# Reordering the start of the pipeline and the drain of the last chunk on the tensor, vector and GpSimd engines

A Trainium2 kernel in raw Bass, reviewed for correctness before it was run.

## The reference

~~~python
import numpy as np
import jax
import jax.numpy as jnp
def _softmax(x, axis=-1):
    return jax.nn.softmax(x, axis=axis)
def _gelu(x):
    return jax.nn.gelu(x, approximate=True)
def _silu(x):
    return jax.nn.silu(x)
def _sigmoid(x):
    return jax.nn.sigmoid(x)
def _layernorm(x, axis=-1, eps=1e-05):
    m = jnp.mean(x, axis=axis, keepdims=True)
    v = jnp.var(x, axis=axis, keepdims=True)
    return (x - m) / jnp.sqrt(v + eps)
def _scatter_add(tgt, idx, src, axis=0):
    return tgt.at[idx].add(src)
def _segment_sum(src, seg, n):
    return jax.ops.segment_sum(src, seg, n)
kernel_name = 'mk_sandwich_d1_jaxref_r8_e66c07'
def setup_inputs(seed: int=0):
    np.random.seed(seed)
    _w = jnp.asarray
    def _L0_attn_setup():
        import math
        import jax, jax.numpy as jnp
        import numpy as np
        DIM = 128
        HID = 256
        QK = 128
        G = 32
        B, N = (4, 512)
        NUM_BUCKETS = 32
        MAX_DIST = 128
        def _rel_pos_bias(rel_emb, g, scale):
            pos = jnp.arange(g)
            rel = pos[None, :] - pos[:, None]
            n = -rel
            nb = NUM_BUCKETS // 2
            ret = (n < 0).astype(jnp.int32) * nb
            n = jnp.abs(n)
            max_exact = nb // 2
            is_small = n < max_exact
            val_large = max_exact + (jnp.log(jnp.maximum(n, 1).astype(jnp.float32) / max_exact) / math.log(MAX_DIST / max_exact) * (nb - max_exact)).astype(jnp.int32)
            val_large = jnp.minimum(val_large, nb - 1)
            bucket = ret + jnp.where(is_small, n, val_large)
            return rel_emb[bucket, 0] * scale
        def _layernorm(x, g, b, eps=1e-05):
            mu = jnp.mean(x, axis=-1, keepdims=True)
            var = jnp.mean((x - mu) ** 2, axis=-1, keepdims=True)
            return (x - mu) * jax.lax.rsqrt(var + eps) * g + b
        key = jax.random.key(seed)
        ks = jax.random.split(key, 8)
        return {'x': jax.random.normal(ks[0], (B, N, DIM), dtype=jnp.float32), 'ln_g': jnp.ones((DIM,), jnp.float32), 'ln_b': jnp.zeros((DIM,), jnp.float32), 'W_h': jax.random.normal(ks[1], (DIM, 2 * HID), jnp.float32) * 0.02, 'b_h': jnp.zeros((2 * HID,), jnp.float32), 'W_qk': jax.random.normal(ks[2], (DIM, QK), jnp.float32) * 0.02, 'b_qk': jnp.zeros((QK,), jnp.float32), 'os_gamma': jax.random.normal(ks[3], (4, QK), jnp.float32) * 0.02, 'os_beta': jnp.zeros((4, QK), jnp.float32), 'rel_emb': jax.random.normal(ks[4], (NUM_BUCKETS, 1), jnp.float32) * 0.02, 'W_out': jax.random.normal(ks[5], (HID, DIM), jnp.float32) * 0.02, 'b_out': jnp.zeros((DIM,), jnp.float32)}
    _L0_attn_in = _L0_attn_setup()
    def _L0_ffn_setup():
        import jax, jax.numpy as jnp
        import numpy as np
        D_IN, D_HID = (128, 512)
        def _ternary(key, shape):
            return jax.random.randint(key, shape, -1, 2).astype(jnp.float32)
        def _tlin(x, w, s):
            return jnp.einsum('bsi,oi->bso', x, w) * s
        key = jax.random.key(seed)
        ks = jax.random.split(key, 12)
        inv = lambda fan: 1.0 / np.sqrt(fan).astype(np.float32)
        return {'x': jax.random.normal(ks[0], (4, 256, D_IN), dtype=jnp.float32), 'w1_w': _ternary(ks[1], (D_HID, D_IN)), 'w1_s': jax.random.uniform(ks[2], (D_HID,), dtype=jnp.float32) * inv(D_IN), 'w2_w': _ternary(ks[3], (D_HID, D_IN)), 'w2_s': jax.random.uniform(ks[4], (D_HID,), dtype=jnp.float32) * inv(D_IN), 'h1_w': _ternary(ks[5], (D_HID, D_HID)), 'h1_s': jax.random.uniform(ks[6], (D_HID,), dtype=jnp.float32) * inv(D_HID), 'h2_w': _ternary(ks[7], (D_HID, D_HID)), 'h2_s': jax.random.uniform(ks[8], (D_HID,), dtype=jnp.float32) * inv(D_HID), 'w3_w': _ternary(ks[9], (D_IN, D_HID)), 'w3_s': jax.random.uniform(ks[10], (D_IN,), dtype=jnp.float32) * inv(D_HID)}
    _L0_ffn_in = _L0_ffn_setup()
    _d = {'L0_attn_x': _L0_attn_in['x'], 'L0_attn_ln_g': _L0_attn_in['ln_g'], 'L0_attn_ln_b': _L0_attn_in['ln_b'], 'L0_attn_W_h': _L0_attn_in['W_h'], 'L0_attn_b_h': _L0_attn_in['b_h'], 'L0_attn_W_qk': _L0_attn_in['W_qk'], 'L0_attn_b_qk': _L0_attn_in['b_qk'], 'L0_attn_os_gamma': _L0_attn_in['os_gamma'], 'L0_attn_os_beta': _L0_attn_in['os_beta'], 'L0_attn_rel_emb': _L0_attn_in['rel_emb'], 'L0_attn_W_out': _L0_attn_in['W_out'], 'L0_attn_b_out': _L0_attn_in['b_out'], 'L0_ffn_w1_w': _L0_ffn_in['w1_w'], 'L0_ffn_w1_s': _L0_ffn_in['w1_s'], 'L0_ffn_w2_w': _L0_ffn_in['w2_w'], 'L0_ffn_w2_s': _L0_ffn_in['w2_s'], 'L0_ffn_h1_w': _L0_ffn_in['h1_w'], 'L0_ffn_h1_s': _L0_ffn_in['h1_s'], 'L0_ffn_h2_w': _L0_ffn_in['h2_w'], 'L0_ffn_h2_s': _L0_ffn_in['h2_s'], 'L0_ffn_w3_w': _L0_ffn_in['w3_w'], 'L0_ffn_w3_s': _L0_ffn_in['w3_s']}
    _x0 = _d['L0_attn_x']
    _d['L0_attn_x'] = jax.random.normal(jax.random.fold_in(jax.random.key(seed), 1), (16, 256, 128), dtype=_x0.dtype)
    del _x0
    return _d
def reference(L0_attn_x, L0_attn_ln_g, L0_attn_ln_b, L0_attn_W_h, L0_attn_b_h, L0_attn_W_qk, L0_attn_b_qk, L0_attn_os_gamma, L0_attn_os_beta, L0_attn_rel_emb, L0_attn_W_out, L0_attn_b_out, L0_ffn_w1_w, L0_ffn_w1_s, L0_ffn_w2_w, L0_ffn_w2_s, L0_ffn_h1_w, L0_ffn_h1_s, L0_ffn_h2_w, L0_ffn_h2_s, L0_ffn_w3_w, L0_ffn_w3_s):
    def _L0_attn_ref(x, ln_g, ln_b, W_h, b_h, W_qk, b_qk, os_gamma, os_beta, rel_emb, W_out, b_out):
        import math
        import jax, jax.numpy as jnp
        import numpy as np
        DIM = 128
        HID = 256
        QK = 128
        G = 32
        B, N = (4, 512)
        NUM_BUCKETS = 32
        MAX_DIST = 128
        def _rel_pos_bias(rel_emb, g, scale):
            pos = jnp.arange(g)
            rel = pos[None, :] - pos[:, None]
            n = -rel
            nb = NUM_BUCKETS // 2
            ret = (n < 0).astype(jnp.int32) * nb
            n = jnp.abs(n)
            max_exact = nb // 2
            is_small = n < max_exact
            val_large = max_exact + (jnp.log(jnp.maximum(n, 1).astype(jnp.float32) / max_exact) / math.log(MAX_DIST / max_exact) * (nb - max_exact)).astype(jnp.int32)
            val_large = jnp.minimum(val_large, nb - 1)
            bucket = ret + jnp.where(is_small, n, val_large)
            return rel_emb[bucket, 0] * scale
        def _layernorm(x, g, b, eps=1e-05):
            mu = jnp.mean(x, axis=-1, keepdims=True)
            var = jnp.mean((x - mu) ** 2, axis=-1, keepdims=True)
            return (x - mu) * jax.lax.rsqrt(var + eps) * g + b
        b, n = (x.shape[0], x.shape[1])
        ng = n // G
        normed = _layernorm(x, ln_g, ln_b)
        hid = jax.nn.silu(normed @ W_h + b_h)
        v, gate = (hid[..., :HID], hid[..., HID:])
        qk = jax.nn.silu(normed @ W_qk + b_qk)
        heads = qk[..., None, :] * os_gamma + os_beta
        quad_q, lin_q, quad_k, lin_k = [heads[..., h, :] for h in range(4)]
        def grp(t):
            return t.reshape(b, ng, G, t.shape[-1])
        quad_q, quad_k, lin_q, lin_k, vg = map(grp, (quad_q, quad_k, lin_q, lin_k, v))
        sim = jnp.einsum('bgid,bgjd->bgij', quad_q, quad_k) / G
        sim = sim + _rel_pos_bias(rel_emb, G, QK ** 0.5)
        attn = jax.nn.relu(sim) ** 2
        quad_out = jnp.einsum('bgij,bgje->bgie', attn, vg)
        lin_kv = jnp.einsum('bgnd,bgne->bde', lin_k, vg) / n
        lin_out = jnp.einsum('bde,bgnd->bgne', lin_kv, lin_q)
        out = (quad_out + lin_out).reshape(b, n, HID)
        out = gate * out
        return out @ W_out + b_out + x
    def _L0_ffn_ref(x, w1_w, w1_s, w2_w, w2_s, h1_w, h1_s, h2_w, h2_s, w3_w, w3_s):
        import jax, jax.numpy as jnp
        import numpy as np
        D_IN, D_HID = (128, 512)
        def _ternary(key, shape):
            return jax.random.randint(key, shape, -1, 2).astype(jnp.float32)
        def _tlin(x, w, s):
            return jnp.einsum('bsi,oi->bso', x, w) * s
        h = jax.nn.silu(_tlin(x, w1_w, w1_s)) * _tlin(x, w2_w, w2_s)
        h = jax.nn.gelu(_tlin(h, h1_w, h1_s), approximate=False)
        h = jax.nn.gelu(_tlin(h, h2_w, h2_s), approximate=False)
        return _tlin(h, w3_w, w3_s)
    x = L0_attn_x
    x = x + _layernorm(_L0_attn_ref(_layernorm(x, axis=-1), L0_attn_ln_g, L0_attn_ln_b, L0_attn_W_h, L0_attn_b_h, L0_attn_W_qk, L0_attn_b_qk, L0_attn_os_gamma, L0_attn_os_beta, L0_attn_rel_emb, L0_attn_W_out, L0_attn_b_out), axis=-1)
    x = x + _layernorm(_L0_ffn_ref(_layernorm(x, axis=-1), L0_ffn_w1_w, L0_ffn_w1_s, L0_ffn_w2_w, L0_ffn_w2_s, L0_ffn_h1_w, L0_ffn_h1_s, L0_ffn_h2_w, L0_ffn_h2_s, L0_ffn_w3_w, L0_ffn_w3_s), axis=-1)
    return x
_drawn_inputs = setup_inputs
def setup_inputs(seed=0):
    import zlib
    import numpy as np
    out = dict(_drawn_inputs(seed))
    spreads = {'L0_attn_ln_g': (1.0, 0.6),
     'L0_attn_ln_b': (0.0, 0.8),
     'L0_attn_b_h': (0.0, 0.8),
     'L0_attn_b_qk': (0.0, 2.0),
     'L0_attn_os_beta': (0.0, 0.8),
     'L0_attn_b_out': (0.0, 0.8)}
    factors = {'L0_attn_W_h': 8.0,
     'L0_attn_W_qk': 8.0,
     'L0_attn_os_gamma': 8.0,
     'L0_attn_rel_emb': 8.0,
     'L0_attn_W_out': 8.0}
    for name, (base, spread) in spreads.items():
        noise = np.random.default_rng([zlib.crc32(name.encode()), seed]).standard_normal(out[name].shape)
        drawn = base * np.exp(spread * noise) if base else spread * noise
        out[name] = jnp.asarray(drawn.astype(out[name].dtype))
    for name, factor in factors.items():
        out[name] = (out[name] * factor).astype(out[name].dtype)
    return out
~~~

## The kernel before

This version deadlocked:

~~~text
DeadlockException: Deadlock detected!
simulate(): machine quiescent with 23 timeline(s) still parked — deadlock:
  core 0 I-1803: parked on SemWait { wait: SyncWait { sync_type: semaphore, id: 182, ant_name: Some("x1t_ps"), wait_mode: sem_ge_imm, wait_value: Some(1), wait_reg: None }, receive_overhead_ns: 8 }
  core 0 I-1805: parked on DeviceAcquire { device: Engine { engine: Activation, component: WAIT_STAGE }, role: OTHER, parts: DeviceParts { mask: 65535, mode: 0 } }
  core 0 I-1807: parked on DeviceAcquire { device: Engine { engine: Activation, component: WAIT_STAGE }, role: OTHER, parts: DeviceParts { mask: 65535, mode: 0 } }
  core 0 I-2134: parked on SemWait { wait: SyncWait { sync_type: semaphore, id: 183, ant_name: Some("x1t_hi_set"), wait_mode: sem_ge_imm, wait_value: Some(1), wait_reg: None }, receive_overhead_ns: 7 }
  core 0 I-2136: parked on DeviceAcquire { device: Engine { engine: DVE, component: WAIT_STAGE }, role: OTHER, parts: DeviceParts { mask: 65535, mode: 0 } }
  core 0 I-2138: parked on DeviceAcquire { device: Engine { engine: DVE, component: WAIT_STAGE }, role: OTHER, parts: DeviceParts { mask: 65535, mode: 0 } }
  core 0 I-2140: parked on DeviceAcquire { device: Engine { engine: DVE, component: WAIT_STAGE }, role: OTHER, parts: DeviceParts { mask: 65535, mode: 0 } }
[cut]
~~~

Parts that the change does not touch are left out, as marked.

~~~python
from contextlib import ExitStack
import numpy as np
import concourse.bass as bass
from concourse import mybir
P = 128
DIM = 128
HID = 256
FFN = 512
TOKENS = 4096
ROW = 256
GROUP = 32
CHUNK = 512
CHUNKS = TOKENS // CHUNK
TILES = CHUNK // P
ROWS = CHUNK // ROW
KF = FFN // P
KH = HID // P
BUCKETS = 32
MAX_DIST = 128
EPS = 1e-5
WARM_UP = 10
MASKED = -1e38
W1, W2, H1, H2, W3 = 0, FFN, 2 * FFN, 2 * FFN + KF * FFN, 2 * FFN + 2 * KF * FFN
FFN_COLS = W3 + KF * DIM
FFN_PIECES = [(W1, H1), (H1, H2), (H2, FFN_COLS)]
WV, WG, WQK, WOUT = 0, HID, 2 * HID, 2 * HID + DIM
ATT_COLS = WOUT + KH * DIM
C_LNG, C_LNB, C_BG, C_BQK, C_GAMMA, C_BETA = 0, 1, 2, 4, 5, 9
C_S1, C_S2, C_SH1, C_SH2, C_S3 = 13, 17, 21, 25, 29
VEC_COLS = 30
QUAD_Q, LIN_Q, QUAD_K, LIN_K = range(4)
WHOLE = (slice(0, CHUNK), range(TILES), 0)
HALVES = [(CHUNKS - 1 + h, (slice(h * ROW, (h + 1) * ROW), range(2 * h, 2 * h + 2), 4 - 4 * h))
# ... lines 34 to 37 left out
ALU = mybir.AluOpType
ACT = mybir.ActivationFunctionType
AX_X = mybir.AxisListType.X
def build(nc, x, att_w, ffn_w, vectors, bias_v, b_out, rel_emb, one_hot, own_keys, identity, out):
    ctx = ExitStack()
    with ctx:
        def sb(name, shape, dt=F32):
            return ctx.enter_context(nc.sbuf_tensor(name, shape, dt))
        def sem(name):
            return ctx.enter_context(nc.semaphore(name))
        att = sb("att", [P, ATT_COLS])
        att_hi = sb("att_hi", [P, WOUT], F32R)
        att_lo = sb("att_lo", [P, WOUT], F32R)
        ffn = sb("ffn", [P, FFN_COLS])
        ffn_hi = sb("ffn_hi", [P, FFN_COLS], F32R)
        ffn_lo = sb("ffn_lo", [P, FFN_COLS], F32R)
# ... lines 54 to 62 left out
        BR = GROUP + 1
# ... lines 64 to 113 left out
        NORMS = ("x0", "x", "att", "x1", "ffn")
# ... lines 115 to 118 left out
        bank = [ctx.enter_context(nc.psum_tensor(f"bank{b}", [P, CHUNK], F32)) for b in range(8)]
        B_LAST, B_V, B_TURN1, B_KV, B_GATE, B_SIM, B_TURN, B_TOK = 0, (1, 2), 3, 5, (4, 5), 4, 6, 7
        B_REL, B_BIAS = (3, 0), 2
        B_LAST_Z, B_Z = 3, 1
# ... lines 123 to 169 left out
        def turn1_bank(i):
            return B_TURN if isinstance(i, int) and i == CHUNKS - 1 else B_TURN1
        block = ctx.enter_context(nc.Block())
        @block.sync
        def _(sp):
# ... lines 175 to 192 left out
            a, b = FFN_PIECES[0]
            sp.dma_start(ffn[:, a:b], ffn_w[:, a:b]).then_inc(ffn_in[0], 16)
            sp.dma_start(att[:, WOUT:ATT_COLS], att_w[:, WOUT:ATT_COLS]).then_inc(out_w_in, 16)
            for p, (a, b) in list(enumerate(FFN_PIECES))[1:]:
                sp.dma_start(ffn[:, a:b], ffn_w[:, a:b]).then_inc(ffn_in[p], 16)
            load_x(2)
            with sp.Fori(1, CHUNKS - 2) as i:
                load_residual(i)
                load_x(i + 2)
                store(i - 1)
            load_residual(CHUNKS - 2)
            store(CHUNKS - 3)
            load_residual(CHUNKS - 1)
            store(CHUNKS - 2)
            for f, (s, tiles, b) in HALVES:
                sp.wait_ge(out_ready, f + 1)
                sp.dma_start(out_chunks[CHUNKS - 1][:, tiles[0]:tiles[-1] + 1, :],
                             y_out[:, tiles[0]:tiles[-1] + 1, :]).then_inc(out_free, 16)
            sp.wait_ge(out_free, 16 * (CHUNKS + 2))
        @block.tensor
        def _(pe):
# ... lines 214 to 281 left out
            def project_out(i):
# ... lines 283 to 288 left out
                last.then_inc(proj_ps, 1)
            def turn_x1_hat(i):
                pe.wait_ge(x1_hat_set, i + 1)
                if isinstance(i, int) and i == CHUNKS - 1:
                    pe.wait_ge(lin_k_set, CHUNKS)
                for t in range(TILES):
                    last = pe.transpose(bank[turn1_bank(i)][:, cols(t)], x1_hat[:, t, :], ident[:, :])
                last.then_inc(x1t_ps, 1)
            def weigh(ps, at, hi, lo, start, stop, with_lo):
                w = slice(at, at + P)
                pe.matmul(ps, ffn_hi[:, w], hi, start=start, stop=False)
                if with_lo:
                    pe.matmul(ps, ffn_lo[:, w], hi, start=False, stop=False)
                return pe.matmul(ps, ffn_hi[:, w], lo, start=False, stop=stop)
            def gated_layer(f, with_lo, part=WHOLE, blocks=range(KF)):
                s, tiles, b0 = part
                for m in blocks:
                    for at, b, done in ((W1, 2 * m % 4, w1_ps), (W2, 2 * m % 4 + 1, w2_ps)):
                        if m >= 2 and at == W1:
                            pe.wait_ge(silu_set, KF * f + m - 1)
                        if m >= 2 and at == W2:
                            pe.wait_ge(h0_set, KF * f + m - 1)
                        weigh(bank[b0 + b][:, s], at + m * P, x1t_hi[:, s], x1t_lo[:, s], True, True,
                              with_lo).then_inc(done, 1)
            def hidden_layer(f, at, hi, lo, hi_set, lo_set, done, blocks, with_lo, part):
                s, tiles, b0 = part
                def product(m, k):
                    return weigh(bank[b0 + m][:, s], at + k * FFN + m * P, hi[:, k, s], lo[:, k, s],
                                 k == 0, k == KF - 1, with_lo)
                early = [m for m in blocks if m < KF - 1]
                for k in range(KF - 1):
                    pe.wait_ge(hi_set, KF * f + k + 1)
                    pe.wait_ge(lo_set, KF * f + k + 1)
                    product(early[0], k)
                for m in early[1:]:
                    for k in range(KF - 1):
                        product(m, k)
                pe.wait_ge(hi_set, KF * f + KF)
                pe.wait_ge(lo_set, KF * f + KF)
                for m in early:
                    product(m, KF - 1).then_inc(done, 1)
                if KF - 1 in blocks:
                    for k in range(KF):
                        last = product(KF - 1, k)
                    last.then_inc(done, 1)
            def first_hidden_layer(f, with_lo, part=WHOLE, blocks=range(KF)):
                pe.wait_ge(silu_set, KF * f + KF)
                pe.wait_ge(h0_set, KF * f + KF - 1)
                hidden_layer(f, H1, h0_hi, h0_lo, h0_hi_set, h0_lo_set, h1_ps, blocks, with_lo, part)
            def second_hidden_layer(f, with_lo, part=WHOLE):
                hidden_layer(f, H2, g1_hi, g1_lo, g1_hi_set, g1_lo_set, h2_ps, range(KF), with_lo, part)
            def last_layer(f, blocks, with_lo, part=WHOLE):
                s, tiles, b0 = part
                for k in blocks:
                    pe.wait_ge(g2_hi_set, KF * f + k + 1)
                    pe.wait_ge(g2_lo_set, KF * f + k + 1)
                    last = weigh(bank[b0 + B_LAST][:, s], W3 + k * DIM, g2_hi[:, k, s], g2_lo[:, k, s],
                                 k == 0, k == KF - 1, with_lo)
                if KF - 1 in blocks:
                    last.then_inc(w3_ps, 1)
            def turn_z(f, tiles, to_bank):
                pe.wait_ge(z_set, f + 1)
                for t in tiles:
                    last = pe.transpose(bank[to_bank][:, cols(t)], z_t[:, cols(t)], ident[:, :])
                last.then_inc(z_tok_ps, 1)
            pe.wait_ge(consts_set, 1)
            for n in range(WARM_UP):
                pe.matmul(bank[0][:, :], h0_hi[:, 0, 0:P], h0_hi[:, 0, :], start=True, stop=True)
            pe.wait_ge(att_in, 16)
            pe.wait_ge(lnb_set, 1)
            pe.matmul(bank[B_BIAS][0:BR, 0:HID], lnb_pair[:, :], att[:, WV:WV + HID],
                      start=True, stop=True).then_inc(bias_ps, 1)
            for k in range(KH + 1):
                last = pe.matmul(bank[B_BIAS][:, HID + k:HID + k + 1], att[:, WG + k * P:WG + (k + 1) * P],
                                 col(C_LNB), start=True, stop=True)
            last.then_inc(bias_ps, 1)
            pe.wait_ge(ident_in, 16)
            turn_x_hat(0)
            pe.wait_ge(rel_in, 48)
            pe.wait_ge(rel_wide_set, 1)
            for n in range(2):
                last = pe.matmul(bank[B_REL[n]][:, :], rel_wide[:, :], hot[:, n * CHUNK:(n + 1) * CHUNK],
                                 start=True, stop=True)
            last.then_inc(rel_ps, 1)
            pe.wait_ge(att_split, 1)
            project_qk(0)
            project_gate(0)
            pe.wait_ge(bias_split, 1)
            pe.wait_ge(gqk_set, 1)
            project_v(0)
            turn_x_hat(1)
            similarities(0)
            pe.wait_ge(xt_lo_set, 2)
            turn_keys(0)
            pe.wait_ge(qk_set, 1)
            project_qk(1, after_projection=False)
            keys_values(0)
            mix(0)
            pe.wait_ge(out_w_in, 16)
            pe.wait_ge(qk_set, 2)
            project_out(0)
            project_v(1)
            turn_keys(1)
            project_gate(1)
            similarities(1)
            keys_values(1)
            mix(1)
            pe.wait_ge(lo_summed, len(FFN_PIECES))
            pe.matmul(bank[0][0:1, 0:len(FFN_PIECES)], ones[:, :], lo_sums[:, :],
                      start=True, stop=True).then_inc(lo_ps, 1)
            turn_x1_hat(0)
            def steps(with_lo):
                def ffn_and_attention(i, ahead):
                    f = i - 1
                    pe.wait_ge(x1t_hi_set, f + 1)
                    pe.wait_ge(x1t_lo_set, f + 1)
                    gated_layer(f, with_lo)
                    project_out(i)
                    first_hidden_layer(f, with_lo)
                    if ahead:
                        turn_x_hat(i + 1)
                    second_hidden_layer(f, with_lo)
                    if ahead:
                        project_qk(i + 1)
                    last_layer(f, range(KF - 1), with_lo)
                    if ahead:
                        project_v(i + 1, range(TILES // 2))
                    else:
                        turn_x1_hat(i)
                    last_layer(f, [KF - 1], with_lo)
                    if ahead:
                        project_v(i + 1, range(TILES // 2, TILES))
                        pe.wait_ge(qk_set, i + 2)
                        turn_z(f, range(TILES), B_TOK)
                        turn_keys(i + 1)
                        project_gate(i + 1)
                        similarities(i + 1)
                        keys_values(i + 1)
                        turn_x1_hat(i)
                        mix(i + 1)
                with pe.Fori(1, CHUNKS - 1) as i:
                    ffn_and_attention(i, True)
                ffn_and_attention(CHUNKS - 1, False)
                (fa, a), (fb, b) = HALVES
                pe.wait_ge(x1t_hi_set, CHUNKS)
                pe.wait_ge(x1t_lo_set, CHUNKS)
                pe.wait_ge(y_att_set, CHUNKS)
                gated_layer(fa, with_lo, a, range(KF // 2))
                turn_z(CHUNKS - 2, range(TILES), B_LAST_Z)
                gated_layer(fa, with_lo, a, range(KF // 2, KF))
                pe.wait_ge(z_hat_set, CHUNKS - 1)
                gated_layer(fb, with_lo, b, range(KF // 2))
                first_hidden_layer(fa, with_lo, a, range(KF // 2))
                gated_layer(fb, with_lo, b, range(KF // 2, KF))
                first_hidden_layer(fa, with_lo, a, range(KF // 2, KF))
                first_hidden_layer(fb, with_lo, b)
                second_hidden_layer(fa, with_lo, a)
                second_hidden_layer(fb, with_lo, b)
                last_layer(fa, range(KF), with_lo, a)
                last_layer(fb, range(KF), with_lo, b)
                for f, (s, tiles, b0) in HALVES:
                    turn_z(f, tiles, b0 + B_Z)
            pe.wait_ge(lo_flag_set, 1)
            has_lo = pe.value_load(lo_flag[0:1, 0:1], min_val=0, max_val=1)
            with pe.If(has_lo):
                steps(True)
            with pe.Else():
                steps(False)
        @block.scalar
        def _(act):
            def activations_qk(i):
                act.wait_ge(qk_ps, i + 1)
                act.activation(qk_t[:, :], bank[B_TOK][:, :], ACT.Silu,
                               bias=bias_gqk[:, KH:KH + 1]).then_inc(qk_set, 1)
            def activations_v(i):
                for n in range(2):
                    act.wait_ge(v_ps, 2 * i + n + 1)
                    act.activation(v_tok[:, 2 * n:2 * n + 2, :].rearrange("p t d -> p (t d)"),
                                   bank[B_V[n]][:, :], ACT.Silu).then_inc(v_set, 1)
            def copy_keys(i):
                act.wait_ge(lin_k_ps, i + 1)
                act.copy(flat(lin_k), bank[B_TURN][:, :]).then_inc(lin_k_set, 1)
            def activations_gate(i):
                for k in range(KH):
                    act.wait_ge(gate_ps, KH * i + k + 1)
                    act.activation(gate_t[:, k, :], bank[B_GATE[k]][:, :], ACT.Silu,
                                   bias=bias_gqk[:, k:k + 1]).then_inc(gate_set, 1)
            def round_x_hat(i):
                act.wait_ge(xt_ps, i + 1)
                act.copy(xt_hi[:, :], bank[B_TURN][:, :]).then_inc(xt_hi_set, 1)
            def scale_kv(i):
                act.wait_ge(kv_ps, i + 1)
                act.mul(flat(lin_kv), bank[B_KV][:, :], 1.0 / ROW).then_inc(kv_set, 1)
            def round_ffn(p):
                a, b = FFN_PIECES[p]
                act.wait_ge(ffn_in[p], 16)
                act.copy(ffn_hi[:, a:b], ffn[:, a:b]).then_inc(ffn_rounded, 1)
            def sum_ffn_low(p):
                a, b = FFN_PIECES[p]
                act.wait_ge(ffn_split, p + 1)
                act.activation(ffn[:, a:b], ffn_lo[:, a:b].bitcast(F32), ACT.Abs,
                               accum_out=lo_sums[:, p:p + 1]).then_inc(lo_summed, 1)
            def round_x1_hat(i):
                act.wait_ge(x1t_ps, i + 1)
                act.copy(x1t_hi[:, :], bank[turn1_bank(i)][:, :]).then_inc(x1t_hi_set, 1)
            def silu_w1(f, part=WHOLE):
                s, tiles, b0 = part
                for m in range(KF):
                    act.wait_ge(w1_ps, KF * f + m + 1)
                    act.activation(silu_t[:, m, s], bank[b0 + 2 * m % 4][:, s], ACT.Silu,
                                   scale=col(C_S1 + m)).then_inc(silu_set, 1)
            def gelus(f, ps_done, scale, hi, hi_set, part=WHOLE):
                s, tiles, b0 = part
                for m in range(KF):
                    act.wait_ge(ps_done, KF * f + m + 1)
                    act.activation(gelu_t[:, m, s], bank[b0 + m][:, s], ACT.Gelu,
                                   scale=col(scale + m))
                    act.activation(hi[:, m, s], bank[b0 + m][:, s], ACT.Gelu,
                                   scale=col(scale + m)).then_inc(hi_set, 1)
            def scale_z(f, part=WHOLE):
                s, tiles, b0 = part
                act.wait_ge(w3_ps, f + 1)
                act.mul(z_t[:, s], bank[b0 + B_LAST][:, s], col(C_S3)).then_inc(z_set, 1)
            act.dma_start(rel[:, :], rel_emb).then_inc(rel_in, 16)
            act.dma_start(hot[:, :], one_hot).then_inc(rel_in, 16)
            act.dma_start(own_key[:, :], own_keys).then_inc(rel_in, 16)
            act.wait_ge(consts_set, 1)
            for row in (0, GROUP):
                act.dma_start(bias_raw[row:row + 1, :], bias_v).then_inc(bias_in, 16)
            act.dma_start(bout[:, :], b_out.partition_broadcast(P)).then_inc(bout_in, 16)
            act.activation(unused[:, :], ones[:, :], ACT.Silu)
            act.wait_ge(att_scaled, 1)
            act.copy(att_hi[:, :], att_g).then_inc(att_rounded, 1)
            round_x_hat(0)
            act.wait_ge(gqk_set, 1)
            activations_qk(0)
            activations_gate(0)
            activations_v(0)
            round_x_hat(1)
            copy_keys(0)
            round_ffn(0)
            act.wait_ge(lin_q_head, 1)
            act.wait_ge(quad_heads, 1)
            activations_qk(1)
            scale_kv(0)
            round_ffn(1)
            round_ffn(2)
            activations_v(1)
            sum_ffn_low(0)
            copy_keys(1)
            activations_gate(1)
            sum_ffn_low(1)
            scale_kv(1)
            round_x1_hat(0)
            sum_ffn_low(2)
            def step(i, ahead):
# ... lines 545 to 556 left out
                round_x1_hat(i)
            with act.Fori(1, CHUNKS - 1) as i:
                step(i, True)
            step(CHUNKS - 1, False)
            scale_z(CHUNKS - 2)
            for f, part in HALVES:
                silu_w1(f, part)
            for f, part in HALVES:
                gelus(f, h1_ps, C_SH1, g1_hi, g1_hi_set, part)
            for f, part in HALVES:
                gelus(f, h2_ps, C_SH2, g2_hi, g2_hi_set, part)
            for f, part in HALVES:
                scale_z(f, part)
        @block.vector
        def _(dve):
            def statistics(name, i, tile_of, tiles=range(TILES)):
# ... lines 573 to 579 left out
                last.then_inc(mv_done[name], 1)
            def normalize(name, to, tile_of, done, root=0, tiles=range(TILES)):
                for t in tiles:
                    last = dve.tensor_scalar(to[:, t, :], tile_of(t), mv[name][:, t, 0:1],
                                             rstd[name][:, root + t:root + t + 1],
                                             ALU.subtract, ALU.mult)
                last.then_inc(done, 1)
# ... lines 587 to 597 left out
            def x_normalize_twice(i):
                name, n, source = x_norm_of(i)
                dve.wait_ge(rstd_done[name], n + 1)
                normalize(name, x_hat, of(source), x_hat_set, root=TILES)
            def x_normalize(i):
                name, n, source = x_norm_of(i)
# ... lines 604 to 652 left out
            def low_x1_hat(i):
                dve.wait_ge(x1t_hi_set, i + 1)
                dve.tensor_tensor(x1t_lo[:, :], bank[turn1_bank(i)][:, :], x1t_hi[:, :].bitcast(F32),
                                  ALU.subtract).then_inc(x1t_lo_set, 1)
            def gated_layer(f, part=WHOLE):
                s, tiles, b0 = part
                def product(m):
# ... lines 660 to 677 left out
            def z_statistics(f, b=B_TOK, tiles=range(TILES)):
                dve.wait_ge(z_tok_ps, f + 1)
                statistics("ffn", f, of_bank(b), tiles)
            def z_normalize(f, b=B_TOK, tiles=range(TILES)):
                dve.wait_ge(rstd_done["ffn"], f + 1)
                normalize("ffn", z_hat, of_bank(b), z_hat_set, tiles=tiles)
            dve.memset(h0_hi[:, 0, :].bitcast(F32), 1.0)
            dve.memset(minus_half[:, :], -0.5)
# ... lines 686 to 690 left out
            x_statistics(0)
            dve.wait_ge(consts_set, 1)
            dve.wait_ge(vec_in, 16)
            for c in (0, GROUP):
                last = dve.tensor_copy(lnb_pair[:, c:c + 1], col(C_LNB))
            last.then_inc(lnb_set, 1)
            dve.wait_ge(rel_in, 48)
            dve.tensor_scalar(rel_wide[:, :], rel[:, 0:1].broadcast_to([BUCKETS, P]), 1.0, None,
                              ALU.mult).then_inc(rel_wide_set, 1)
            dve.wait_ge(att_in, 16)
            dve.tensor_scalar(att_g, att[:, 0:WOUT], col(C_LNG), None, ALU.mult).then_inc(att_scaled, 1)
            x_statistics(1)
            x_normalize_twice(0)
            dve.wait_ge(att_rounded, 1)
            dve.tensor_tensor(att_lo[:, :], att_g, att_hi[:, :].bitcast(F32),
                              ALU.subtract).then_inc(att_split, 1)
            dve.wait_ge(bias_ps, 2)
            dve.wait_ge(bias_in, 32)
            dve.tensor_tensor(bias_gqk[:, :], bank[B_BIAS][:, HID:HID + KH + 1], col(C_BG, KH + 1), ALU.add).then_inc(gqk_set, 1)
            dve.tensor_tensor(bias_sum[:, :], bank[B_BIAS][0:BR, 0:HID], bias_raw[:, :], ALU.add).then_inc(bias_added, 1)
            low_x_hat(0)
            dve.wait_ge(bias_added, 1)
            dve.tensor_copy(bias_rnd[:, :], bias_sum[:, :])
            dve.tensor_copy(bias_rows[:, :], bias_sum[:, :]).then_inc(bias_added, 1)
            dve.wait_ge(bias_added, 2)
            dve.tensor_tensor(bias_rows[GROUP:BR, :], bias_sum[GROUP:BR, :],
                              bias_rnd[GROUP:BR, :].bitcast(F32), ALU.subtract).then_inc(bias_split, 1)
            x_normalize_twice(1)
            heads(0)
            x_normalize(0)
            dve.wait_ge(rel_ps, 1)
            half = GROUP // 2
            for n in range(2):
                last = dve.tensor_tensor(rel_picked[:, n * half:(n + 1) * half, :],
                                         bank[B_REL[n]][:, :].rearrange("p (q k) -> p q k", k=GROUP),
                                         own_key[:, :].unsqueeze(1).broadcast_to([P, half, GROUP]), ALU.mult)
            last.then_inc(rel_set, 1)
            dve.wait_ge(rel_set, 1)
            dve.reduce_sum(rel_group[:, :], rel_picked, AX_X).then_inc(rel_set, 1)
            dve.wait_ge(rel_set, 2)
            for g in range(P // GROUP):
                s = slice(g * GROUP, (g + 1) * GROUP)
                last = dve.tensor_scalar(rel_bias[s, s], rel_group[s, :], float(DIM) ** 0.5, None, ALU.mult)
            last.then_inc(rel_set, 1)
            low_x_hat(1)
            dve.wait_ge(rel_set, 3)
            attention(0)
            heads(1)
            x_normalize(1)
            gate_mix(0)
            add_x_norm(0)
            y_normalize(0)
            add_x(0)
            x1_statistics(0)
            attention(1)
            x1_normalize(0)
            low_x1_hat(0)
            dve.wait_ge(lo_ps, 1)
            dve.reduce_sum(lo_total[:, :], bank[0][0:1, 0:len(FFN_PIECES)], AX_X).then_inc(lo_total_set, 1)
            dve.wait_ge(lo_total_set, 1)
            dve.tensor_scalar(lo_flag[:, :], lo_total[:, :], 0.0, None, ALU.is_gt).then_inc(lo_flag_set, 1)
            def low_gelu1(f, m):
                low_gelu(f, m, g1_hi, g1_lo, g1_hi_set, g1_lo_set)
            def low_gelu2(f, m):
                low_gelu(f, m, g2_hi, g2_lo, g2_hi_set, g2_lo_set)
            def step(i, ahead):
                f = i - 1
                if ahead:
                    x_statistics(i + 1)
                gate_mix(i)
                gated_layer(f)
                add_x_norm(i)
                low_gelu1(f, 0)
                if ahead:
                    x_normalize_twice(i + 1)
                low_gelu1(f, 1)
                y_normalize(i)
                low_gelu1(f, 2)
                add_x(i)
                low_gelu1(f, 3)
                x1_statistics(i)
                if ahead:
                    low_x_hat(i + 1)
                    x_normalize(i + 1)
                low_gelu2(f, 0)
                low_gelu2(f, 1)
                x1_normalize(i)
                low_gelu2(f, 2)
                low_gelu2(f, 3)
                if ahead:
                    heads(i + 1)
                    z_statistics(f)
                    attention(i + 1)
                low_x1_hat(i)
                if ahead:
                    z_normalize(f)
            with dve.Fori(1, CHUNKS - 1) as i:
                step(i, True)
            step(CHUNKS - 1, False)
            (fa, a), (fb, b) = HALVES
            z_statistics(CHUNKS - 2, B_LAST_Z)
            gated_layer(fa, a)
            z_normalize(CHUNKS - 2, B_LAST_Z)
            gated_layer(fb, b)
            for hi, lo, hi_set, lo_set in ((g1_hi, g1_lo, g1_hi_set, g1_lo_set),
                                           (g2_hi, g2_lo, g2_hi_set, g2_lo_set)):
                for f, part in HALVES:
                    for m in range(KF):
                        low_gelu(f, m, hi, lo, hi_set, lo_set, part)
            for f, (s, tiles, b0) in HALVES:
                z_statistics(f, b0 + B_Z, tiles)
            for f, (s, tiles, b0) in HALVES:
                z_normalize(f, b0 + B_Z, tiles)
        @block.gpsimd
        def _(pool):
            def after(semaphore, value):
                pool.wait_ge(semaphore, value)
                pool.sem_inc(waits_passed, 1)
            def root(name, i, twice=False, tiles=range(TILES)):
                after(mv_done[name], i + 1)
                a, b = tiles[0], tiles[-1] + 1
                last = pool.tensor_scalar(arg[name][:, a:b], mv[name][:, a:b, 1], 1.0, EPS,
                                          ALU.mult, ALU.add)
                if twice:
                    last = pool.tensor_scalar(arg[name][:, TILES:2 * TILES], mv[name][:, :, 1], 1.0 + EPS,
                                              EPS * EPS, ALU.mult, ALU.add)
                    b = 2 * TILES
                last.then_inc(arg_done[name], 1)
                pool.wait_ge(arg_done[name], i + 1)
                pool.tensor_tensor(rstd[name][:, a:b], arg[name][:, a:b], minus_half[:, a:b],
                                   ALU.pow).then_inc(rstd_done[name], 1)
            def root_x(i):
                name, n, source = x_norm_of(i)
                root(name, n, twice=True)
            def add_b_out(i):
                pool.wait_ge(x_normed, i + 1)
                if follows_another(i):
                    pool.wait_ge(y_att_set, i)
                pool.tensor_tensor(x_norm_b[:, :, :], x_norm[:, :, :],
                                   bout[:, :].unsqueeze(1).broadcast_to([P, TILES, DIM]),
                                   ALU.add).then_inc(norm_b_set, 1)
            def lin_q(i):
                after(qk_set, i + 1)
                pool.tensor_scalar(head_t[:, LIN_Q, :], qk_t[:, :], col(C_GAMMA + LIN_Q),
                                   col(C_BETA + LIN_Q), ALU.mult, ALU.add).then_inc(lin_q_head, 1)
            def round_h0(f, part=WHOLE):
                s, tiles, b0 = part
                for m in range(KF):
                    after(h0_set, KF * f + m + 1)
                    pool.tensor_scalar(h0_hi[:, m, s], h0[:, m, s], 1.0, 0.0,
                                       ALU.mult, ALU.add).then_inc(h0_hi_set, 1)
            def keep_x1(f):
                if follows_another(f):
                    pool.wait_ge(out_ready, f)
                after(x1_set, f + 1)
                pool.tensor_scalar(flat(x1_res), flat(x1), 1.0, 0.0, ALU.mult, ALU.add).then_inc(x1_kept, 1)
            def make_out(f):
                pool.wait_ge(z_hat_set, f + 1)
                pool.wait_ge(out_free, 16 * f + 16)
                pool.tensor_tensor(flat(y_out), flat(z_hat), flat(x1_res), ALU.add).then_inc(out_ready, 1)
            pool.wait_ge(consts_set, 1)
            root_x(0)
            pool.wait_ge(vec_in, 16)
            pool.wait_ge(bout_in, 16)
            root_x(1)
            lin_q(0)
            add_b_out(0)
            def low_ffn(p):
                a, b = FFN_PIECES[p]
                pool.wait_ge(ffn_rounded, p + 1)
                pool.tensor_tensor(ffn_lo[:, a:b], ffn[:, a:b], ffn_hi[:, a:b].bitcast(F32),
                                   ALU.subtract).then_inc(ffn_split, 1)
            low_ffn(0)
            low_ffn(1)
            pool.wait_ge(mix_ps, KH)
            lin_q(1)
            root("att", 0)
            add_b_out(1)
            root("x1", 0)
            keep_x1(0)
            low_ffn(2)
            def step(i, ahead):
                if ahead:
                    root_x(i + 1)
                round_h0(i - 1)
                root("att", i)
                root("x1", i)
                if ahead:
                    add_b_out(i + 1)
                    lin_q(i + 1)
                root("ffn", i - 1)
                make_out(i - 1)
                keep_x1(i)
            with pool.Fori(1, CHUNKS - 1) as i:
                step(i, True)
            step(CHUNKS - 1, False)
            for f, part in HALVES:
                round_h0(f, part)
            for f, (s, tiles, b0) in HALVES:
                root("ffn", f, tiles=tiles)
            for f, (s, tiles, b0) in HALVES:
                pool.wait_ge(z_hat_set, f + 1)
                pool.wait_ge(out_free, 16 * CHUNKS)
                a, b = tiles[0], tiles[-1] + 1
                pool.tensor_tensor(y_out[:, a:b, :], z_hat[:, a:b, :], x1_res[:, a:b, :],
                                   ALU.add).then_inc(out_ready, 1)
def _bucket_table():
    pos = np.arange(GROUP)
    n = -(pos[None, :] - pos[:, None])
    nb = BUCKETS // 2
    ret = (n < 0).astype(np.int32) * nb
    n = np.abs(n)
    exact = nb // 2
    ratio = np.log(np.maximum(n, 1).astype(np.float32) / np.float32(exact)) / np.float32(np.log(MAX_DIST / exact))
    large = exact + (ratio * np.float32(nb - exact)).astype(np.int32)
    return ret + np.where(n < exact, n, np.minimum(large, nb - 1))
def _one_hot():
    hot = _bucket_table()[None, :, :] == np.arange(BUCKETS)[:, None, None]
    return hot.reshape(BUCKETS, -1).astype(np.float32)
def _blocks(w):
    o, n = w.shape
    return w.T.reshape(n // P, P, o).transpose(1, 0, 2).reshape(P, -1)
def _columns(v):
    return v.reshape(-1, P).T
def kernel(**inputs):
    import concourse.bacc as _bacc
    from concourse.bass_utils import run_bass_kernel_spmd as _run
    a = {k.removeprefix("L0_"): np.asarray(v) for k, v in inputs.items()}
    w_h, b_h = a["attn_W_h"], a["attn_b_h"]
    w_out = a["attn_W_out"].reshape(KH, P, DIM).transpose(1, 0, 2).reshape(P, -1)
    layout = {
        "x": a["attn_x"].reshape(TOKENS, DIM),
        "att_w": np.concatenate([w_h, a["attn_W_qk"], w_out], axis=1),
        "ffn_w": np.concatenate([_blocks(a[f"ffn_{n}_w"]) for n in ("w1", "w2", "h1", "h2", "w3")], axis=1),
        "vectors": np.concatenate(
            [_columns(v) for v in (a["attn_ln_g"], a["attn_ln_b"], b_h[HID:], a["attn_b_qk"],
                                   a["attn_os_gamma"], a["attn_os_beta"], a["ffn_w1_s"], a["ffn_w2_s"],
                                   a["ffn_h1_s"], a["ffn_h2_s"], a["ffn_w3_s"])], axis=1),
        "bias_v": b_h[:HID].reshape(1, HID),
        "b_out": a["attn_b_out"].reshape(1, DIM),
        "rel_emb": a["attn_rel_emb"],
        "one_hot": _one_hot(),
        "own_keys": np.tile(np.eye(GROUP, dtype=np.float32), (P // GROUP, 1)),
        "identity": np.eye(P, dtype=np.float32),
    }
    nc = _bacc.Bacc("TRN2", target_bir_lowering=False, num_devices=1)
    arrays, args = {}, []
    for name, v in layout.items():
        v = np.ascontiguousarray(v)
        arrays[f"in_{name}"] = v
        args.append(nc.dram_tensor(f"in_{name}", v.shape, F32, kind="ExternalInput").ap())
    out = nc.dram_tensor("out_x", (TOKENS, DIM), F32, kind="ExternalOutput").ap()
    build(nc, *args, out)
    r = _run(nc, [arrays], core_ids=[0])
    return r.results[0]["out_x"].reshape(inputs["L0_attn_x"].shape)
~~~

## The change

The change removes the circular wait before the main loop by transposing chunk 0's normalized x1 before the tensor engine waits for the FFN residue sums. It also reworks the drain. While the z statistics, root and output of chunk 6 are finished, the first half of chunk 7 already runs its gated and hidden layers, and one block of the second half is started early. GpSimd's work for chunk 6's output moves out of the final `step` so that rounding `h0` for the halves is not held up.

~~~diff
--- before.py
+++ after.py
@@ -392,12 +392,12 @@
             project_gate(1)
             similarities(1)
             keys_values(1)
             mix(1)
+            turn_x1_hat(0)
             pe.wait_ge(lo_summed, len(FFN_PIECES))
             pe.matmul(bank[0][0:1, 0:len(FFN_PIECES)], ones[:, :], lo_sums[:, :],
                       start=True, stop=True).then_inc(lo_ps, 1)
-            turn_x1_hat(0)
             def steps(with_lo):
                 def ffn_and_attention(i, ahead):
                     f = i - 1
                     pe.wait_ge(x1t_hi_set, f + 1)
@@ -435,12 +435,12 @@
                 pe.wait_ge(y_att_set, CHUNKS)
                 gated_layer(fa, with_lo, a, range(KF // 2))
                 turn_z(CHUNKS - 2, range(TILES), B_LAST_Z)
                 gated_layer(fa, with_lo, a, range(KF // 2, KF))
+                gated_layer(fb, with_lo, b, range(1))
+                first_hidden_layer(fa, with_lo, a, range(KF // 2))
                 pe.wait_ge(z_hat_set, CHUNKS - 1)
-                gated_layer(fb, with_lo, b, range(KF // 2))
-                first_hidden_layer(fa, with_lo, a, range(KF // 2))
-                gated_layer(fb, with_lo, b, range(KF // 2, KF))
+                gated_layer(fb, with_lo, b, range(1, KF))
                 first_hidden_layer(fa, with_lo, a, range(KF // 2, KF))
                 first_hidden_layer(fb, with_lo, b)
                 second_hidden_layer(fa, with_lo, a)
                 second_hidden_layer(fb, with_lo, b)
@@ -787,10 +787,10 @@
             with dve.Fori(1, CHUNKS - 1) as i:
                 step(i, True)
             step(CHUNKS - 1, False)
             (fa, a), (fb, b) = HALVES
+            gated_layer(fa, a)
             z_statistics(CHUNKS - 2, B_LAST_Z)
-            gated_layer(fa, a)
             z_normalize(CHUNKS - 2, B_LAST_Z)
             gated_layer(fb, b)
             for hi, lo, hi_set, lo_set in ((g1_hi, g1_lo, g1_hi_set, g1_lo_set),
                                            (g2_hi, g2_lo, g2_hi_set, g2_lo_set)):
@@ -877,16 +877,20 @@
                 root("x1", i)
                 if ahead:
                     add_b_out(i + 1)
                     lin_q(i + 1)
-                root("ffn", i - 1)
-                make_out(i - 1)
-                keep_x1(i)
+                    root("ffn", i - 1)
+                    make_out(i - 1)
+                    keep_x1(i)
             with pool.Fori(1, CHUNKS - 1) as i:
                 step(i, True)
             step(CHUNKS - 1, False)
-            for f, part in HALVES:
-                round_h0(f, part)
+            (fa, a), (fb, b) = HALVES
+            round_h0(fa, a)
+            root("ffn", CHUNKS - 2)
+            round_h0(fb, b)
+            make_out(CHUNKS - 2)
+            keep_x1(CHUNKS - 1)
             for f, (s, tiles, b0) in HALVES:
                 root("ffn", f, tiles=tiles)
             for f, (s, tiles, b0) in HALVES:
                 pool.wait_ge(z_hat_set, f + 1)
~~~

## The check

The check is the build for the chip, then a run in the instruction-level simulator with its race detector on. The run must end, and the outputs must be finite and agree with the reference within bounds. The ways it can end:

A. it passes
B. a data race: two accesses to the same memory (SBUF, PSUM or DRAM) that nothing orders, a PSUM bank conflict among them
C. a semaphore race: a wait that different increments can meet, or an increment or clear that is not ordered with a wait and can change what the wait sees
D. deadlock or hang: instructions wait on each other for ever, whether the build finds the cycle, the simulator stops, or the run times out
E. NaN or inf turns up in an output or on the way
F. wrong values: finite, but they differ from the reference by more than the check allows
G. a read of memory that was never written or still holds another tile's data, or an access out of bounds
H. the build refuses the kernel: no space, an operand or instruction that the hardware rules do not allow, or a check of the builder such as low-precision accumulation
I. the chip stops the program with an error

## The review, before the run

**The old cycle.** ACT runs `round_x1_hat(0)` before `sum_ffn_low(2)`. PE waited `lo_summed` 3 before the transposes that raise `x1t_ps`. PE now does `turn_x1_hat(0)` first. Its input is ready, because the trace shows DVE already at `low_x1_hat(0)`, past `x1_normalize(0)`. ACT then reaches `sum_ffn_low(2)`, which needs `ffn_split` 3. Pool gets there through `keep_x1(0)` and `low_ffn(2)`, neither of which waits on the lo sum. `lo_ps`, `lo_flag_set` and the branch follow.

**Banks at the start.** `turn_x1_hat(0)` writes bank 3, which held `B_REL[0]`. DVE read that long before `x1_hat_set`, which PE waits on. The lo matmul uses bank 0, and `pe.wait_ge(lo_flag_set, 1)` comes before `gated_layer(0)` reuses it. Safe.

**Drain, deadlock.** The halves are f=7 (banks 4-7) and f=8 (banks 0-3).
- PE: gated 7 (m 0-1), `turn_z(6)`, gated 7 (m 2-3), gated 8 (m 0), hidden 7 (blocks 0-1), wait `z_hat_set` 7, then the rest.
- DVE: `gated_layer(7)`, z statistics 6, z normalize 6, `gated_layer(8)`.
- Pool: `round_h0(7)`, `root("ffn", 6)`, `round_h0(8)`, `make_out(6)`, `keep_x1(7)`.
- ACT: `scale_z(6)`, then silu 7, silu 8, gelus.

DVE's low halves of 7 need Pool's `round_h0(7)`, now ahead of the root. The root needs `mv_done["ffn"]` 7, which DVE raises after `gated_layer(7)`. DVE and Pool were swapped together, so no cycle appears. PE's hidden 7 needs `silu_set` 32 and `h0_*_set` 32, none behind `z_hat_set`. Gated 8 at m=2 and m=3 needs `silu_set` and `h0_set` 33 and 34, from blocks already issued.

**Drain, banks.**
- Gated 8, m=0 writes banks 0 and 1 before the z wait. Bank 0 was read by `scale_z(6)`, covered by `z_set` 7 in `turn_z(6)`. Bank 1 was read by the second gelu, covered by `g2_hi_set`.
- Bank 3 holds chunk 6's z. Gated 8 first touches it at m=1, after `pe.wait_ge(z_hat_set, CHUNKS - 1)`.
- Hidden 7, blocks 0-1 writes banks 4 and 5, released by `silu_set` 32 and `h0_set` 31.
- The Trainium skill's PSUM page says a starting matmul clears written-bits for the whole bank. The halves never share a bank, so no open sum is lost.

**Counts.** `w1_ps` and `w2_ps` reach 29-32, then 33, then 34-36. `h1_ps` goes 29-30, 31-32, 33-36. `z_tok_ps`, `mv_done["ffn"]`, `rstd_done["ffn"]` and `z_hat_set` give 7, 8, 9. `out_ready` gives 7 from `make_out(6)`, then 8 and 9. `make_out(6)` waits `out_free` 112; the final adds wait 128 and SP 160. These fit if the omitted code supplies one initial 16.

**Reuse.**
- `z_hat`: `make_out(6)` precedes `root("ffn", 7)` on Pool, and `z_normalize(7)` waits for that root.
- `x1_res`: `keep_x1(7)` waits `out_ready` 7, so `make_out(6)` has read it. The final add reads it after Pool has waited on `arg_done["ffn"]` 8, raised by a later Pool instruction. The Trainium skill's GPSIMD page warns only about partitions owned by another core; this is elementwise.
- `x1` has no writer after `add_x(7)`.
- `gelu_t` and `silu_t`: the f=7 writes are behind `x1t_lo_set` 8, which follows DVE's last reads for f=6. The second gelu of each half waits for `g1_lo_set` through PE.

**Loop.** For `ahead=True` the Pool body is unchanged. The visible orders close without a cycle: `turn_z`, z statistics, `root`, `z_normalize`, `make_out`, `store`.

**Numerics.** No arithmetic changes. Ternary weights leave a zero residue, so the `Else` branch runs.

**Least trust.** The main loop and drain come after the point where the previous version stopped, so that run gives no evidence for them. `project_out`, ACT's `step`, DVE's `gated_layer` and `load_residual` are partly or wholly hidden. A missing wait there would be a race.

Chances: A 70%, B 9%, C 3%, D 9%, E 1%, F 4%, G 1%, H 2%, I 1%.

Forecast: A

## The result

The version passed the check.

## Why

**The start.** In the old code, ACT has `round_x1_hat(0)` before `sum_ffn_low(2)`, and PE has `pe.wait_ge(lo_summed, len(FFN_PIECES))` before `turn_x1_hat(0)`. ACT therefore waited for `x1t_ps` from transposes that PE had not reached. PE waited for a third `lo_summed` that ACT raises only afterwards. The trace shows ACT's wait (`ant_name: Some("x1t_ps")`) and DVE's on `x1t_hi_set`. PE's own line is cut, so its half of the cycle is read from the code. With `turn_x1_hat(0)` first, PE needs only `x1_hat_set` 1, which DVE raises before the place where the trace shows it parked. The passing run shows the cycle is gone.

**Bank 3 in the drain.** `turn_z(CHUNKS - 2, range(TILES), B_LAST_Z)` puts chunk 6's z in bank 3, and DVE reads it through `z_normalize(CHUNKS - 2, B_LAST_Z)`. The second half has bank base 0. Its block 0 writes banks 0 and 1, and its block 1 writes banks 2 and 3. `gated_layer(fb, with_lo, b, range(1))` stays clear of bank 3, and blocks 1 to 3 follow `pe.wait_ge(z_hat_set, CHUNKS - 1)`. Moving the old `range(KF // 2)` ahead of that wait would have let PE overwrite bank 3 while DVE may still read it (not run).

**Banks 0 and 1.** `scale_z(6)` read bank 0, and `turn_z` has waited for its `z_set` 7. The last gelus read bank 1, and `last_layer` has waited for `g2_hi_set`.

**Counts that name a block only by order.** `w1_ps` and `w2_ps` reach 32 with the first half's four blocks, so the early block of the second half is number 33. Had it been issued before the first half's blocks 2 and 3, ACT would have taken count 31 for the wrong bank (not run). `h1_ps` keeps 29 to 32 for the first half for the same reason.

**DVE and Pool moved together.** DVE now runs `gated_layer(fa, a)` before `z_statistics`, and Pool runs `round_h0(fa, a)` before `root("ffn", CHUNKS - 2)`. Suppose Pool had kept the root first. In code order, Pool's root would stand before `round_h0(fa, a)`, and DVE's `gated_layer(fa, a)` before `z_statistics`. The root waits for `mv_done["ffn"]` 7 from `z_statistics`. DVE would wait for `h0_hi_set` from Pool, if its `h0_lo` subtraction sits in the omitted part of `gated_layer`. That would be a deadlock (not run).

**`keep_x1` moved with `make_out`.** `pool.wait_ge(out_ready, f)` in `keep_x1(7)` needs the seventh `out_ready`, which `make_out(6)` raises. Left inside the last `step`, `keep_x1(7)` would stand before `make_out(6)` in Pool's own queue and wait for ever, provided `follows_another(7)` is true (not run). In the new order, under the same proviso, that wait also ensures that `make_out(6)` has finished with `z_hat` and `x1_res` before `keep_x1(7)` overwrites `x1_res` and `root("ffn", 7)` lets `z_hat` be written again.

**What is not settled.** The earlier run stopped with ACT and DVE still before the loop, so no run compares the old drain with the new one. The two parts of the change were not run apart. The omitted bodies are known only through the pass. Ternary weights should select the `Else` branch, but no output shows which branch ran, so at most one setting of `with_lo` is tested. No time is shown.

## On a chip

The pass does not settle the numbers on silicon. No chip run of this kernel is shown, so its timing and results there remain open.

## The review in hindsight

The forecast was right. Two steps decided it. One paired the DVE swap with the Pool swap ("DVE and Pool were swapped together, so no cycle appears"). The other placed the second half's blocks in their banks and found bank 3 first touched at m=1, behind `pe.wait_ge(z_hat_set, CHUNKS - 1)`. The count of `w1_ps` and `h1_ps` across the two halves closed the wrong-block suspicion.

One argument did not name every link in the code. For `z_hat` the review relied on `make_out(6)` preceding `root("ffn", 7)` on Pool. A second link is `pool.wait_ge(out_ready, f)` in `keep_x1(7)`, which it used only for `x1_res`. It also did not remark that the same wait forces `keep_x1(7)` to stand after `make_out(6)`.

Its doubt about the omitted bodies was fair, since the earlier run had stopped with ACT and DVE still before the loop.

## What to carry to other kernels

When a wait and a producer change places on one engine, write down the order of the other engines that feed that wait; the old version hung because ACT and PE each put the wait before the work the other needed. When work is moved ahead of a wait, list the banks and buffers that each block touches, on the engines that follow it too, and keep behind the wait any block that touches what the wait protects. Where one semaphore counts blocks of several parts, check that the issue order still gives each block its number. After a deadlock, treat all code behind the stop as untested.
